# A change to a kernel

A Trainium2 kernel in raw Bass. Each change is traced through the code before it is run; then its result is given, and at the end why.

## The inputs

From the reference program:

~~~python
kernel_name = 'mk_adaln_attn_ffn_d1_seqx_r4_95f5b3'
~~~

The reference program's inputs, by name, type and shape:

~~~text
x: float32 [64, 64, 256]
condB_deltat: float32 [64]
itok_B_0_2: int32 [64]
L0_cond_amplitudes: float32 [64]
L0_cond_frequencies: float32 [64]
L0_attn_W_qkv: float32 [768, 256]
L0_attn_W_o: float32 [256, 256]
L0_attn_log_gamma: float32 [16]
L0_cond2_W1: float32 [256, 64]
L0_cond2_b1: float32 [64]
L0_cond2_v: float32 [64]
L0_ffn_clip_x: float32 [1]
L0_ffn_clip_down: float32 [1]
L0_ffn_w_gate: float32 [704, 256]
L0_ffn_w_up: float32 [704, 256]
L0_ffn_w_down: float32 [256, 704]
~~~

## The kernel

This version passes the check below. Parts that the changes do not touch are left out, as marked.

~~~python
from contextlib import ExitStack
import numpy as np
import concourse.bass as bass
from concourse import mybir
ALU = mybir.AluOpType
ACT = mybir.ActivationFunctionType
AX = mybir.AxisListType
F32 = mybir.dt.float32
F32R = mybir.dt.float32r
BF16 = mybir.dt.bfloat16
I32 = mybir.dt.int32
I8 = mybir.dt.int8
RMAX = bass.bass_isa.ReduceOp.max
P = 128
B, S, D = 64, 64, 256
NH, DK = 16, 16
NA = 64
NI = 704
TOK = B * S
DC = D // P
HC = NH // DC
HW = D // 2
PP = 4
TG = PP * P
G = TOK // TG
NPAIR = TOK // P
IC = -(-NI // P)
LAST = IC - 1
IH = NI - LAST * P
TB = 1024
NB = TOK // TB
U = 2 * LAST + 1
V = LAST + 1
LENT, LENT_LAST = (3,), (0, 3)
TURN = [2 * i for i in range(LAST)] + [U - 1] + [2 * i + 1 for i in range(LAST)]
T_HALF = LAST + 1
T_LENT = (3, 4, 5)
QMAX = 127.0
LN_EPS = 1e-5
NEG = 1e30
TWO_PI = 2.0 * np.pi
PI_1 = 6.28125
PI_2 = float(np.float32(np.floor((TWO_PI - PI_1) * 2**20) / 2**20))
PI_3 = TWO_PI - PI_1 - PI_2
ROUND = 1.5 * 2.0**23
RSQRT_SEED = float(0x5F3759DF)
NEWTON = 3
def build(nc, x, x_t, deltat, kinds, amp, freq, w_qkv_t, w_o_t, log_gamma, w1, b1, v, clip_x, clip_down, w_gate, w_up, w_down, out):
    x_g = x.rearrange("b s d -> (b s) d").rearrange("(g p q) d -> g q p d", p=PP, q=P)
    out_c = out.rearrange("b s d -> (b s) d").rearrange("(n k q) d -> n q k d", k=2, q=P)
    xt_g = x_t.rearrange("(c p) (g t) -> g p c t", p=P, t=TG)
    cs_dram = nc.dram_tensor("cs_dram", [2, TOK], F32).ap()
    x1_dram = nc.dram_tensor("x1_dram", [TOK, D], F32).ap()
    x1_g = x1_dram.rearrange("(g p q) d -> g q p d", p=PP, q=P)
    x1_c = x1_dram.rearrange("(n k q) d -> n q k d", k=2, q=P)
    with ExitStack() as ctx:
        def sb(name, shape, dt=F32):
            return ctx.enter_context(nc.sbuf_tensor(name, shape, dt))
        def sem(name):
            return ctx.enter_context(nc.semaphore(name))
        psum = ctx.enter_context(nc.psum_tensor("psum", [P, 8 * 512], F32))
        bank = [psum[:, 512 * i:512 * i + 512] for i in range(8)]
        arena = sb("arena", [P, NB * U * 512])
        at = [0]
        def carve(n):
            at[0] += n
            return arena[:, at[0] - n:at[0]]
        qblk = carve(DC * HC * TG).rearrange("p (c h t) -> p c h t", c=DC, h=HC)
        vpad = carve(PP * 2 * 512).rearrange("p (n b k) -> p n b k", n=PP, b=2)
        dec = carve(4 * 512).rearrange("p (i k) -> p i k", i=4)
        kT = carve(DC * TG).rearrange("p (c t) -> p c t", c=DC)
        ksq = carve(DC * TG).rearrange("p (c k) -> p c k", c=DC)
        xres, x1 = (carve(PP * D).rearrange("p (n d) -> p n d", n=PP) for _ in range(2))
        xrot_flat = carve(DC * TG)
        xrot = xrot_flat.rearrange("p (n d) -> p n d", n=PP)
        xrotT = xrot_flat.rearrange("p (c t) -> p c t", c=DC)
        sm, ex = (carve(PP * S).rearrange("p (n l) -> p n l", n=PP) for _ in range(2))
        pT = carve(TG)
        tanhT = carve(TG // 2)
        pblk = carve(PP * P).rearrange("p (n j) -> p n j", n=PP)
        mask_t = carve(PP * S).rearrange("p (n l) -> p n l", n=PP)
        rot_flat = carve(2 * TG)
        rot = rot_flat.rearrange("p (r n d) -> p r n d", r=2, n=PP)
        rotT = rot_flat.rearrange("p (r t) -> p r t", r=2)
        hid = arena[:, :].rearrange("p (n k) -> p n k", k=512)
        def span(v):
            return 1024 if v < LAST else 512
        def hid_step(n, v):
            return arena[:, bass.ds(512 * (U * n + 2 * v), span(v))]
        hid_q = arena[:, :].bitcast(BF16).rearrange("p (n k) -> p n k", k=1024)
        pooled = sb("pooled", [P, DC * TOK])
        pooledT = pooled[:, :].rearrange("p (c t) -> p c t", c=DC)
        at_raw = [0]
        def raw(rows, cols, dt=F32):
            n = rows * cols * (1 if dt == I8 else 4) // 4
            at_raw[0] += n
            return pooled[:, at_raw[0] - n:at_raw[0]].bitcast(dt).rearrange("p (r d) -> p r d", r=rows)
        raw_qkv, raw_o = raw(DC, 3 * D), raw(DC, D)
        raw_gu, raw_d = [raw(IC, D) for _ in range(2)], raw(DC, NI)
# ... lines 100 to 112 left out
        xinT = xin[:, :, :].rearrange("p n d -> p (n d)").rearrange("p (c t) -> p c t", c=DC)
        cs_rows = sb("cs_rows", [P, 2, TG])
        cs_T = sb("cs_T", [2 * NPAIR, P])
        wT, wT_lo = sb("wT", [P, 3, DC, D], F32R), sb("wT_lo", [P, 3, DC, D], F32R)
        woT, woT_lo = sb("woT", [P, DC, D], F32R), sb("woT_lo", [P, DC, D], F32R)
        yT, yT_lo = sb("yT", [P, 2, D], F32R), sb("yT_lo", [P, 2, D], F32R)
        xT, xT_lo = sb("xT", [P, DC, TG], F32R), sb("xT_lo", [P, DC, TG], F32R)
        x1T = sb("x1T", [P, DC, TG])
        w1_sb = sb("w1_sb", [P, DC, NA])
        b1_col = sb("b1_col", [P, 1])
# ... lines 123 to 126 left out
        dT = sb("dT", [P, IC + 1, D], BF16)
        d_row = sb("d_row", [P, D])
        d_diag = sb("d_diag", [P, DC, P])
        ident = sb("ident", [P, P])
# ... lines 131 to 154 left out
        p_max = sb("p_max", [P, DC * G])
# ... lines 156 to 168 left out
        h_sc = sb("h_sc", [P, 8])
        k_col = sb("k_col", [P, IC])
        h8 = silu[:, :, :].rearrange("p u k -> p (u k)").bitcast(I8)[:, 0:U * 512].rearrange("p (u k) -> p u k", k=512)
# ... lines 172 to 196 left out
        s_sub, ex_ok, p_ok, p_tr, pT_ok, pl_mm, pl_cp, pl_ok = (sem(n) for n in ("s_sub", "ex_ok", "p_ok", "p_tr", "pT_ok", "pl_mm", "pl_cp", "pl_ok"))
        gu_int, gu_tr, gu_ok, d_int, d_tr, dT_ok, dg_ok = (
            sem(n) for n in ("gu_int", "gu_tr", "gu_ok", "d_int", "d_tr", "dT_ok", "dg_ok"))
# ... lines 200 to 203 left out
        h80_ok = sem("h80_ok")
# ... lines 205 to 209 left out
        TRIG, SMALL = 16 * 3, 16 * 8
        S_SEQ = [(0, 0), (1, 0), (0, 1), (1, 1), (2, 0), (2, 1), (3, 0), (3, 1)]
        S_SLOT = [0, 1, 2, 3, 0, 2, 1, 3]
        S_BANK = [7, 6, 4, 5]
        S_LAST = [max(i for i, (q, _) in enumerate(S_SEQ) if q == p) for p in range(PP)]
        def gate_bank(v):
            return psum[:, 2048 * (v % 2):2048 * (v % 2) + span(v)]
        def up_bank(v):
            return psum[:, 2048 * (v % 2) + 1024:2048 * (v % 2) + 1024 + span(v)]
        def is_lent(v, last):
            return v in (LENT_LAST if last else LENT)
        def own(n, v, last):
            return (V - len(LENT)) * n + sum(not is_lent(w, last) for w in range(v)) + 1
        def lent(n, v, last):
            return len(LENT) * n + sum(is_lent(w, last) for w in range(v)) + 1
        def made(engine, n, v, last):
            if is_lent(v, last):
                engine.wait_ge(hl_ok, lent(n, v, last))
            else:
                engine.wait_ge(h_ok, own(n, v, last))
        def before(n, v, last):
            return (n, v - 2, last) if v >= 2 else (n - 1, v + V - 2, False)
        @block.sync
        def _(sp):
# ... lines 234 to 254 left out
            sp.dma_start(xres[:, :, :], x_g[0]).then_inc(xres_in, 16)
            def rows(g):
                sp.wait_ge(rot_done, g)
                sp.dma_start(xinT, xt_g[g]).then_inc(xin_in, 16)
            def cosines(g):
                for k in range(2):
                    sp.dma_start(cs_rows[:, k, :], cs_dram[k, bass.ds(TG * g, TG)].partition_broadcast(P)).then_inc(cs_in, 16)
            def residuals(g):
                sp.wait_ge(x1_done, PP * g)
                sp.dma_start(x1_g[g - 1], x1[:, :, :]).then_inc(x1_out, 16)
                sp.dma_start(xres[:, :, :], x_g[g]).then_inc(xres_in, 16)
# ... lines 266 to 293 left out
        def _(pool):
            count = [0]
            def link(ins):
                count[0] += 1
                ins.then_inc(pool_c, 1)
                pool.wait_ge(pool_c, count[0])
            pool.memset(ident[:, :], 0.0).then_inc(pool_c, 1)
            pool.memset(hmask[:, :], 1.0).then_inc(pool_c, 1)
            pool.memset(bmask[:, :], 0.0).then_inc(pool_c, 1)
# ... lines 303 to 324 left out
            def split_q(g):
                pool.wait_ge(qa_ok, g + 1)
                pool.tensor_tensor(qblk[:, 0, 0, :], q_a, hmask[:, 0:1].to_broadcast([P, TG]), ALU.mult).then_inc(q0_ok, 1)
                for h in range(1, HC - 1):
                    pool.tensor_scalar(qblk[:, 0, h, :], q_a, hmask[:, h:h + 1], 1.0, ALU.mult, ALU.mult).then_inc(q0_ok, 1)
# ... lines 330 to 344 left out
            def low_x(g):
                for k in range(DC):
                    pool.wait_ge(xT_ok, DC * g + k + 1)
                    pool.tensor_tensor(xT_lo[:, k, :], xrotT[:, k, :], xT[:, k, :].bitcast(F32), ALU.subtract).then_inc(xl_ok, 1)
            def allowed(c, first=False):
                def by_kind(k):
                    return kind_g[:, k, :].unsqueeze(2).to_broadcast([P, PP, S])
                def cols(k):
                    return base[:, k, :].unsqueeze(1).to_broadcast([P, PP, S])
                pool.tensor_copy(kind_g[:, :, :], kind[:, :, bass.ds(PP * c, PP)]).then_inc(mask_c, 1)
                if not first:
                    pool.wait_ge(s_sub, c)
# ... lines 357 to 399 left out
            def multiply(n, last):
                for v in range(V):
                    if is_lent(v, last):
                        pool.wait_ge(up_ok, lent(n, v, last))
                        pool.tensor_tensor(hid_step(n, v), up[:, 0:span(v)], silu_2[:, v % 2, 0:span(v)], ALU.mult).then_inc(hl_ok, 1)
# ... lines 405 to 407 left out
            pool.wait_ge(hm_ok, 1)
            pool.partition_all_reduce(h_sc[:, 1:2], h_sc[:, 0:1], P, RMAX).then_inc(hm_all, 1)
            def add_up(n, tiles):
                for j in tiles:
                    pool.wait_ge(x1_in_ok[j], 16 * n + 16)
                    pool.wait_ge(sc_ok, 4 * n + j + 1)
                    pool.tensor_tensor(fin[:, j, :, :], fin[:, j, :, :], x1_in[:, j, :, :], ALU.add).then_inc(fin_ok[j], 1)
# ... lines 415 to 418 left out
        def _(act):
# ... lines 420 to 431 left out
            def link(ins):
                count[0] += 1
                ins.then_inc(act_c, 1)
                act.wait_ge(act_c, count[0])
            def integers(raw, ints_8, ints, inv, signal):
                for r in range(raw.shape[1]):
                    ins = act.activation(ints_8[:, r, :], raw[:, r, :], ACT.Identity, scale=inv[:, r:r + 1])
                link(ins)
                act.activation(ints, ints_8, ACT.Copy).then_inc(signal, 1)
            def up_weights():
                for c in range(DC):
                    act.wait_ge(gu_tr, DC + c + 1)
                    o = bank[6 + c][:, :].bitcast(BF16)
                    act.activation(gT[1][:, c, :], o[:, 0:NI], ACT.Copy).then_inc(gu_ok, 1)
                    for b in range(2):
                        act.activation(gT5[1][:, c, b, IH * b:IH * b + IH], o[:, LAST * P:NI], ACT.Copy).then_inc(gu_ok, 1)
            def down_weights():
                act.wait_ge(d_tr, 1)
                act.activation(dT[:, 0:4, :], bank[0][:, :].bitcast(BF16), ACT.Copy).then_inc(dT_ok, 1)
                last_rows = bank[3][:, :].bitcast(BF16)
                act.activation(dT[:, 4, :], last_rows[:, 0:D], ACT.Copy).then_inc(dT_ok, 1)
                for b in range(2):
                    half = slice(IH * b, IH * b + IH)
                    act.activation(dT[half, LAST + b, :], last_rows[half, D:2 * D], ACT.Copy).then_inc(dT_ok, 1)
                act.activation(d_row[:, :], bank[3][:, D:2 * D], ACT.Copy).then_inc(dT_ok, 1)
            def body(g, attn, cond, first=False, more=True):
                c = g - 1
# ... lines 459 to 465 left out
                def k_copies(k):
                    act.wait_ge(k_mm, DC * g + k + 1)
                    act.activation(ksq[:, k, :], bank[6 + k][:, :], ACT.Square).then_inc(ksq_ok, 1)
                    act.activation(kT[:, k, :], bank[6 + k][:, :], ACT.Copy).then_inc(kT_ok, 1)
                def q_copy():
                    act.wait_ge(q_mm, DC * g + 1)
                    act.activation(q_a, bank[4][:, :], ACT.Copy).then_inc(qa_ok, 1)
# ... lines 473 to 476 left out
                if cond:
                    act.wait_ge(x1T_tr, DC * c + 1)
                    act.activation(x1T[:, 0, :], bank[2][:, :], ACT.Copy).then_inc(x1T0_ok, 1)
                if not attn:
                    up_weights()
                if attn:
                    k_copies(1)
                if attn:
                    if not first:
                        q_copy()
                    act.wait_ge(qa_ok, g + 1)
# ... lines 488 to 491 left out
                if cond:
                    act.wait_ge(w1_mm, c + 1)
                    act.activation(tanhT, bank[2][:, 0:TG // 2], ACT.Tanh, bias=b1_col[:, 0:1]).then_inc(tanh_ok, 1)
                if attn:
                    for h in range(HC // 2, HC):
                        act.activation(qblk[:, 1, h, :], bank[5][:, :], ACT.Identity, scale=hmask[:, h:h + 1]).then_inc(q1_ok, 1)
                if cond:
                    act.wait_ge(s_sub, c + 1)
                    act.activation(ex[:, :, :], sm[:, :, :], ACT.Exp).then_inc(ex_ok, 1)
                if not attn:
                    down_weights()
                def y_copy(p):
                    act.wait_ge(y_mm, PP * g + p + 1)
                    act.activation(yT[:, p % 2, :], bank[3 if p % 2 == 0 else 0][:, 0:D], ACT.Copy).then_inc(yT_ok, 1)
                if first:
                    act.wait_ge(cs_tr, 1)
                    act.activation(cs_T[:, :], bank[2][0:2 * NPAIR, 0:P], ACT.Copy).then_inc(csT_ok, 1)
                    act.wait_ge(ld_small, SMALL)
                    act.activation(clip_s[:, 0, :], clip[:, :], ACT.Exp, scale=-1.0).then_inc(lg_exp, 1)
                    act.wait_ge(g_sc_ok[1], 1)
                    integers(raw_gu[1], gu_8[1], gu_ints[1], g_inv[:, 1, :], gu_int)
                if attn:
                    y_copy(0)
                if cond:
                    act.wait_ge(p_tr, c + 1)
                    act.activation(pT, bank[2][:, :], ACT.Copy).then_inc(pT_ok, 1)
                if first:
                    act.wait_ge(d_sc_ok, 1)
                    integers(raw_d, d_8, d_ints[:, :, :], d_amax[:, 1, :], d_int)
                if attn:
                    y_copy(1)
                if first:
                    act.wait_ge(g_sc_ok[0], 1)
                    integers(raw_gu[0], gu_8[0], gu_ints[0], g_inv[:, 0, :], gu_int)
                if cond:
                    for k in range(DC):
                        act.wait_ge(pl_mm, DC * c + k + 1)
                        act.activation(pooledT[:, k, bass.ds(TG * c, TG)], bank[2 - k][:, :], ACT.Copy).then_inc(pl_cp, 1)
                def next_x():
                    act.wait_ge(rot_done, g + 2)
                    act.wait_ge(v_mm, 2 * g + 2)
                    for k in range(DC):
                        act.activation(xT[:, k, :], xrotT[:, k, :], ACT.Copy).then_inc(xT_ok, 1)
                if attn and more and not first:
                    next_x()
                if attn:
                    y_copy(2)
                    y_copy(3)
                if first:
                    next_x()
            act.wait_ge(consts, 1)
            body(0, True, False, True)
            with act.Fori(1, G - 1) as g:
                body(g, True, True)
            body(G - 1, True, True, more=False)
            body(G, False, True)
            def round_rows(i, k):
                act.activation(q8[:, k, :].rearrange("p (c t) -> p c t", c=DC), pooledT[:, :, bass.ds(512 * i, 512)],
                               ACT.Identity, scale=x_sc[:, 4:5]).then_inc(q8_ok, 1)
            def widen_rows(i, k):
                act.wait_ge(q8_ok, i)
                act.activation(xq[:, :, bass.ds(512 * i, 512)], q8[:, k, :].rearrange("p (c t) -> p c t", c=DC),
                               ACT.Copy).then_inc(xq_ok, 1)
            act.activation(silu[:, 0, 0:1], f_col[:, :], ACT.Silu)
            act.wait_ge(xs_ok, 1)
            round_rows(1, 1)
            widen_rows(1, 1)
            def gates(n, first, last):
                for v in range(V):
                    act.wait_ge(g_mm, V * n + v + 1)
                    if not (first and v < 2):
                        made(act, *before(n, v, last))
                    act.activation(silu_2[:, v % 2, 0:span(v)], gate_bank(v), ACT.Silu, scale=gu_x[:, 0, v:v + 1]).then_inc(silu_ok, 1)
                    if is_lent(v, last):
                        act.wait_ge(u_mm, V * n + v + 1)
                        if not (first and v == LENT[0]):
                            act.wait_ge(hl_ok, lent(n, v, last) - 1)
                        act.activation(up[:, 0:span(v)], up_bank(v), ACT.Copy).then_inc(up_ok, 1)
                    if not last:
                        if v == 0:
                            if first:
# ... lines 573 to 585 left out
            def squeeze_ends(n):
                for r, u in enumerate(TURN):
                    if n == 0 and r in T_LENT:
                        continue
                    if n:
                        act.wait_ge(hq_ok, U + V * (n - 2) + r // 2 + 1)
                    act.activation(h8[:, r, :], hid[:, U * n + u, :], ACT.Identity, scale=k_col[:, u // 2:u // 2 + 1]).then_inc(h8_ok, 1)
            def squeeze(n):
                for v in range(V):
                    act.wait_ge(hq_ok, U + V * (n - 2) + v + 1)
                    act.activation(h8_flat[:, 1024 * v:1024 * v + span(v)], hid_step(n, v), ACT.Identity,
                                   scale=k_col[:, v:v + 1]).then_inc(h8_ok, 1)
            squeeze_ends(0)
            with act.Fori(1, NB - 1) as n:
                squeeze(n)
            squeeze_ends(NB - 1)
        @block.tensor
        def _(pe):
            pe.wait_ge(consts, 1)
            def parts(o, n, hi, lo, w_hi, w_lo, low_ready, signal, stationary_w):
                def mm(w, x, k, start=False, stop=False):
                    return pe.matmul(o, w(k), x(k), start=start, stop=stop) if stationary_w else pe.matmul(o, x(k), w(k), start=start, stop=stop)
                for k in range(n):
                    mm(w_hi, hi, k, start=(k == 0))
                    mm(w_lo, hi, k)
                low_ready()
                for k in range(n):
                    last = mm(w_hi, lo, k, stop=(k == n - 1))
                if signal is not None:
                    last.then_inc(signal, 1)
            def scores(g, i):
# ... lines 617 to 631 left out
            def values(g, p):
                pe.wait_ge(v_ok, 2 * PP * g + 2 * p + 2)
                pe.wait_ge(dec_done, 2 * PP * g + S_LAST[p] + 1)
                if p >= 2:
                    pe.wait_ge(yl_ok, PP * g + p - 1)
                y = bank[3 if p % 2 == 0 else 0]
                for c in range(DC):
                    slot = S_SLOT[S_SEQ.index((p, c))]
# ... lines 640 to 648 left out
            def project(g, p, cond):
                pe.wait_ge(yT_ok, PP * g + p + 1)
                if p == 0:
                    if cond:
                        pe.wait_ge(pl_cp, DC * g)
                    else:
                        pe.wait_ge(v_ok, 2 * PP * g + 2 * PP)
                if p >= 2:
                    pe.wait_ge(x1_done, PP * g + p - 1)
                o = bank[1 + p % 2]
                parts(o[:, 0:D], DC, lambda c: yT[:, p % 2, c * P:c * P + P], lambda c: yT_lo[:, p % 2, c * P:c * P + P],
                      lambda c: woT[:, c, :], lambda c: woT_lo[:, c, :], lambda: pe.wait_ge(yl_ok, PP * g + p + 1), o_mm, False)
            def pool_rows(c, k):
                o = bank[2 - k]
                for p in range(PP):
                    last = pe.matmul(o[:, p * P:p * P + P], x1[:, p, k * P:k * P + P], pT[:, p * P:p * P + P], start=True, stop=True)
                last.then_inc(pl_mm, 1)
            def keep_clock(times, o, w, rows):
                for _ in range(times):
                    pe.matmul(o, w[:, :], rows, start=True, stop=True)
            def gate_up_weights():
                pe.wait_ge(dec_done, 2 * PP * G)
                for i in range(2):
                    pe.wait_ge(gu_int, 2)
                    for c in range(DC):
                        o = bank[4 + 2 * i + c][:, :].bitcast(BF16)
                        for k in range(IC):
                            n = P if k < LAST else IH
                            last = pe.transpose(o[:, k * P:k * P + n], gu_ints[i][0:n, k, c * P:c * P + P], identb[0:n, 0:n])
                        last.then_inc(gu_tr, 1)
            def down_weights():
                pe.wait_ge(yl_ok, PP * G)
                pe.wait_ge(x1T1_ok, G)
                pe.wait_ge(d_int, 1)
                for k in range(IC):
                    n = P if k < LAST else IH
                    o = bank[0 if k < 4 else 3][:, :].bitcast(BF16)
                    for c in range(DC):
                        a = (k % 4) * D + c * P
                        pe.transpose(o[0:n, a:a + P], d_ints[:, c, k * P:k * P + n], identb[:, :])
                        if k == LAST:
                            pe.transpose(o[IH:2 * IH, a:a + P], d_ints[:, c, k * P:k * P + n], identb[:, :])
                pe.wait_ge(dg_ok, 1)
                pe.matmul(bank[3][:, D:2 * D], ones[:, :], d_diag[:, :, :], start=True, stop=True).then_inc(d_tr, 1)
            def body(g, attn, cond, first):
                c = g - 1
                if not attn:
                    gate_up_weights()
                if first:
                    keep_clock(18, bank[7][:, 0:P], ident, ident[:, :])
                    for k, half in enumerate((rot_left, rot_done)):
                        pe.wait_ge(half, 1)
                        for p in range(PP):
                            last = pe.transpose(bank[k][:, p * P:p * P + P], xrot[:, p, k * P:k * P + P], ident[:, :])
                        last.then_inc(xT_tr, 1)
                def x1_rows():
                    pe.wait_ge(x1_done, PP * c + PP)
                    for k in range(DC):
                        for p in range(PP):
                            last = pe.transpose(bank[2 + k][:, p * P:p * P + P], x1[:, p, k * P:k * P + P], ident[:, :])
                        last.then_inc(x1T_tr, 1)
                if not attn:
                    x1_rows()
                def low_x():
                    pe.wait_ge(xl_ok, DC * g + DC)
                def rows_and_low_x():
                    x1_rows()
                    low_x()
                def project_x(o, s, j, signal, low_ready=low_x):
                    cols = slice(j * P, j * P + P)
                    parts(o, DC, lambda k: xT[:, k, :], lambda k: xT_lo[:, k, :], lambda k: wT[:, s, k, cols],
                          lambda k: wT_lo[:, s, k, cols], low_ready, signal, True)
                if first:
                    pe.wait_ge(xT_ok, DC)
                    pe.wait_ge(wl_ok, 1)
                    for j in range(DC):
                        project_x(bank[4 + j][:, :], 0, j, q_mm)
                    pe.wait_ge(wk_ok, 2)
                    for j in range(DC):
                        project_x(bank[6 + j][:, :], 1, j, k_mm)
                elif attn:
                    pe.wait_ge(dec_done, 2 * PP * g)
                    pe.wait_ge(xT_ok, DC * g + DC)
                    project_x(bank[6][:, :], 1, 0, k_mm, rows_and_low_x)
                    project_x(bank[7][:, :], 1, 1, k_mm)
                    project_x(bank[4][:, :], 0, 0, q_mm)
                if attn:
                    if not first:
                        pe.wait_ge(yl_ok, PP * g)
                        pe.wait_ge(x1_done, PP * g)
                    for k in range(DC):
                        pe.wait_ge(ksq_ok, DC * g + k + 1)
                        for p in range(PP):
                            last = pe.transpose(bank[k][:, p * P:p * P + P], ksq[:, k, p * P:p * P + P], ident[:, :])
                        last.then_inc(kn_tr, 1)
                    if not first:
                        project_x(bank[5][:, :], 0, 1, q_mm)
                if cond:
# ... lines 747 to 749 left out
                    for k in range(DC):
                        for h in range(2):
                            last = pe.matmul(bank[2][NA * h:NA * h + NA, 0:TG // 2], w1_sb[:, k, :], x1T[:, k, TG // 2 * h:TG // 2 * (h + 1)],
                                             start=(k == 0), stop=(k == DC - 1))
                    last.then_inc(w1_mm, 1)
                if attn:
                    if first:
                        pe.wait_ge(wl_ok, 3)
                    for j in range(2):
                        pe.wait_ge(var_ok, DC * g + j + 1)
                        for p in range(2 * j, 2 * j + 2):
                            tokens = slice(p * P, p * P + P)
                            parts(bank[j][:, (p % 2) * D:(p % 2) * D + D], DC, lambda k: xT[:, k, tokens], lambda k: xT_lo[:, k, tokens],
                                  lambda k: wT[:, 2, k, :], lambda k: wT_lo[:, 2, k, :], lambda: None,
                                  v_mm if p % 2 else None, False)
                if cond:
                    pe.wait_ge(v_rep_ok, 2)
# ... lines 767 to 772 left out
                    last.then_inc(sv_mm, 1)
                if not attn:
                    down_weights()
                    keep_clock(8, bank[1], identb, gu_ints[0][:, 0:2, :])
                if attn:
                    for i in range(4):
                        scores(g, i)
                if first:
                    pe.wait_ge(cs_ok, 2)
                    pe.transpose(bank[2][0:2 * NPAIR, 0:P], cs[:, :, :].rearrange("p k n -> p (k n)"), ident[:, :]).then_inc(cs_tr, 1)
                if attn:
                    values(g, 0)
# ... lines 785 to 816 left out
            def products(n, first, last):
                for v in range(V):
                    for i, done in ((0, g_mm), (1, u_mm)):
                        o = gate_bank(v) if i == 0 else up_bank(v)
                        if first and v == 0 and i == 0:
                            pe.wait_ge(pl_cp, DC * G)
                            pe.wait_ge(gu_ok, 12)
                            pe.wait_ge(xq0_ok, 1)
# ... lines 825 to 851 left out
            def down(n, first, ends):
                for j in range(4):
                    if ends and j % 2 == 0:
                        pe.wait_ge(hq_ok, (0 if first else U + V * (n - 1)) + (T_HALF if j == 0 else U))
                    elif j == 0:
                        pe.wait_ge(hq_ok, U + V * n)
# ... lines 858 to 870 left out
            pe.wait_ge(silu_ok, V * NB)
            pe.wait_ge(dT_ok, 5)
            down(0, True, True)
            with pe.Fori(1, NB - 1) as n:
# ... lines 875 to 877 left out
        def _(dve):
            count = [0]
            def link(ins):
                count[0] += 1
                ins.then_inc(dve_c, 1)
                dve.wait_ge(dve_c, count[0])
# ... lines 884 to 889 left out
            dve.wait_ge(ld_lg, 16)
            dve.tensor_scalar(lg[:, 4, :], lg[:, 0, :], -1.0, None, ALU.mult).then_inc(lg_abs, 1)
            dve.wait_ge(lg_abs, 1)
            dve.tensor_tensor(lg[:, 1, :], lg[:, 4, :], lg[:, 0, :], ALU.max).then_inc(lg_abs, 1)
            dve.wait_ge(lg_exp, 1)
            dve.tensor_scalar(lg[:, 2, :], lg[:, 2, :], 1.0, None, ALU.add).then_inc(lg_one, 1)
            link(dve.tensor_scalar(lg[:, 1, :], lg[:, 0, :], 0.0, None, ALU.min))
            dve.wait_ge(consts, 1)
            dve.tensor_scalar(steps[:, :], steps[:, :], 0.0, None, ALU.max).then_inc(lg_ok, 1)
            dve.wait_ge(ld_trig, TRIG)
            for b in range(2):
# ... lines 901 to 910 left out
            link(dve.tensor_tensor(ang[:, 3, :], ang[:, 3, :], ang[:, 2, :], ALU.min))
            dve.tensor_scalar(ang[:, 3, :], ang[:, 3, :], np.pi / 2, None, ALU.add).then_inc(ang_ok, 1)
            dve.wait_ge(lg_ln, 1)
            dve.tensor_tensor(lg[:, 4, :], lg[:, 1, :], lg[:, 3, :], ALU.subtract).then_inc(lg_ok, 1)
# ... lines 915 to 930 left out
            def low_weights(i, w, hi, lo):
                dve.wait_ge(w_ok, i + 1)
                dve.tensor_tensor(lo, w, hi.bitcast(F32), ALU.subtract).then_inc(wl_ok, 1)
# ... lines 934 to 949 left out
            def gate_weights():
                for c in range(DC):
                    dve.wait_ge(gu_tr, c + 1)
                    o = bank[4 + c][:, :].bitcast(BF16)
                    dve.tensor_copy(gT[0][:, c, :], o[:, 0:NI]).then_inc(gu_ok, 1)
                    for b in range(2):
                        dve.tensor_copy(gT5[0][:, c, b, IH * b:IH * b + IH], o[:, LAST * P:NI]).then_inc(gu_ok, 1)
            low_weights(1, raw_qkv[:, :, 2 * D:3 * D], wT[:, 2, :, :], wT_lo[:, 2, :, :])
            low_weights(2, raw_o, woT[:, :, :], woT_lo[:, :, :])
            def scales(raw, amax, inv, signal):
                link(dve.tensor_reduce(amax, raw, AX.X, ALU.max, apply_absolute_value=True))
                link(dve.tensor_scalar(amax, amax, 1.0 / QMAX, None, ALU.mult))
                dve.reciprocal(inv, amax).then_inc(signal, 1)
            def gu_scales(i):
                dve.wait_ge(ld_gu[i], 16 * 3)
                scales(raw_gu[i], g_sc[:, i, :], g_inv[:, i, :], g_sc_ok[i])
            def down_scales():
                dve.wait_ge(ld_d, 16)
                scales(raw_d, d_amax[:, 0, :], d_amax[:, 1, :], d_sc_ok)
                dve.wait_ge(d_sc_ok, 1)
                dve.tensor_scalar(d_diag[:, 0, :], ident[:, :], d_amax[:, 0, 0:1], None, ALU.mult)
                dve.tensor_scalar(d_diag[:, 1, :], ident[:, :], d_amax[:, 0, 1:2], None, ALU.mult).then_inc(dg_ok, 1)
            gu_scales(1)
            dve.wait_ge(zeros, 1)
            def decays(g, lo, hi):
                for i in range(lo, hi):
                    dve.wait_ge(s_mm, 2 * PP * g + i + 1)
                    c = S_SEQ[i][1]
                    dve.tensor_tensor(dec[:, S_SLOT[i], :], bank[S_BANK[i % 4]][:, :], decay[:, c * HC:c * HC + HC, :],
                                      ALU.mult).then_inc(dec_done, 1)
            def residual(g, p, first):
                dve.wait_ge(o_mm, PP * g + p + 1)
                if p == 0:
                    dve.wait_ge(xres_in, 16 * g + 16)
                    if not first:
                        dve.wait_ge(x1_out, 16 * g)
                dve.tensor_tensor(x1[:, p, :], bank[1 + p % 2][:, 0:D], xres[:, p, :], ALU.add).then_inc(x1_done, 1)
            def low_y(g, p):
                dve.wait_ge(yT_ok, PP * g + p + 1)
                y = bank[3 if p % 2 == 0 else 0]
                dve.tensor_tensor(yT_lo[:, p % 2, :], y[:, 0:D], yT[:, p % 2, :].bitcast(F32), ALU.subtract).then_inc(yl_ok, 1)
            def kind_flags():
                dve.wait_ge(ld_small, SMALL)
                for b in range(2):
                    ins = dve.tensor_copy(kind[S * b:S * b + S, 0, :], kind_i[S * b:S * b + S, :, b])
                link(ins)
                dve.tensor_scalar(kind[:, 1, :], kind[:, 0, :], 1.0, None, ALU.is_equal).then_inc(kinds_f, 1)
                dve.wait_ge(kinds_f, 1)
                dve.tensor_scalar(kind[:, 0, :], kind[:, 0, :], 0.0, None, ALU.is_equal).then_inc(kinds_f, 1)
            def pooling_setup():
                for h in range(2):
                    rows = slice(NA * h, NA * h + NA)
                    dve.tensor_scalar(v_rep[rows, h, :], ones[rows, 0:S], v_col[rows, 0:1], None, ALU.mult).then_inc(v_rep_ok, 1)
                dve.tensor_copy(identb[:, :], ident[:, :]).then_inc(dve_c, 1)
                count[0] += 1
            A_LINKS = 1 + 2 + 3 * NEWTON + 2
            C_LINKS = 7
            def body(g, attn, cond, first):
                c = g - 1
                done = [0, 0]
                def step(ins):
                    done[0] += 1
                    ins.then_inc(attn_c, 1)
                    dve.wait_ge(attn_c, A_LINKS * g + done[0])
                def cstep(ins):
                    done[1] += 1
                    ins.then_inc(cond_c, 1)
                    dve.wait_ge(cond_c, C_LINKS * c + done[1])
                if cond:
                    dve.wait_ge(x1T_tr, DC * c + DC)
                    dve.tensor_copy(x1T[:, 1, :], bank[3][:, :]).then_inc(x1T1_ok, 1)
                if not attn:
                    gate_weights()
                if cond:
                    dve.wait_ge(masks_on, c + 1)
                    cstep(dve.tensor_reduce(cnt[:, :], mask, AX.X, ALU.add))
                    dve.tensor_scalar(mask, mask, -1.0, NEG, ALU.add, ALU.mult).then_inc(cond_c, 1)
                    done[1] += 1
                if attn:
                    for k in range(DC):
                        dve.wait_ge(kn_tr, DC * g + k + 1)
                        dve.tensor_reduce(var[:, k, :, :].rearrange("p n h -> p (n h)"),
                                          bank[k][:, :].rearrange("p (m d) -> p m d", d=DK), AX.X, ALU.add).then_inc(var_ok, 1)
                    dve.wait_ge(var_ok, DC * g + DC)
                    flat = var[:, :, :, :].rearrange("p c n h -> p (c n h)")
                    ve, y, t = newton[:, 0, :], newton[:, 1, :], newton[:, 2, :]
                    step(dve.tensor_scalar(ve, flat, 1.0 / DK, LN_EPS, ALU.mult, ALU.add))
                    step(dve.tensor_scalar(seed[:, 0, :], ve.bitcast(I32), 1, None, ALU.logical_shift_right))
                    step(dve.tensor_scalar(y.bitcast(I32), seed[:, 0, :], -1.0, RSQRT_SEED, ALU.mult, ALU.add))
                    for n in range(NEWTON):
# ... lines 1040 to 1042 left out
                    for b in range(2):
                        step(dve.tensor_scalar(rs_b[:, b, :, :].rearrange("p n (c h) -> p n c h", c=DC),
                                               y.rearrange("p (c n h) -> p n c h", c=DC, n=PP), bmask[:, b:b + 1], None, ALU.mult))
                def scale_v(p):
                    dve.wait_ge(v_mm, 2 * g + p // 2 + 1)
                    rows = bank[p // 2][:, (p % 2) * D:(p % 2) * D + D].rearrange("q (n o d) -> q n o d", o=2, d=DK)
                    for b in range(2):
                        slots = vpad[:, p, b, :].rearrange("q (n s d) -> q n s d", s=4, d=DK)[:, :, 0:4:3, :]
                        norm = rs_b[:, b, p, :].rearrange("q (n o) -> q n o", o=2).unsqueeze(3).to_broadcast([P, NH // 2, 2, DK])
                        dve.tensor_tensor(slots, rows, norm, ALU.mult).then_inc(v_ok, 1)
                if attn:
                    scale_v(0)
                if cond:
                    dve.wait_ge(sv_mm, c + 1)
                    dve.wait_ge(cond_c, C_LINKS * c + 2)
                    cstep(dve.tensor_tensor(sm[:, :, :], bank[2][:, 0:PP * S].rearrange("p (n l) -> p n l", l=S),
                                            mask, ALU.add))
                    cstep(dve.tensor_reduce(sm_c[:, 0, :], sm[:, :, :], AX.X, ALU.max))
                    dve.tensor_tensor(sm[:, :, :], sm[:, :, :], sm_c[:, 0, :].unsqueeze(2).to_broadcast([P, PP, S]),
                                      ALU.subtract).then_inc(s_sub, 1)
                if attn:
                    if first:
                        dve.wait_ge(dec_ok, 2)
                    decays(g, 0, 3)
                    scale_v(1)
                if first:
                    down_scales()
                if cond:
                    dve.wait_ge(ex_ok, c + 1)
                    cstep(dve.tensor_reduce(sm_c[:, 1, :], ex[:, :, :], AX.X, ALU.add))
                    cstep(dve.tensor_tensor(sm_c[:, 2, :], sm_c[:, 1, :], cnt[:, :], ALU.mult))
                    cstep(dve.reciprocal(sm_c[:, 3, :], sm_c[:, 2, :]))
                    for b in range(2):
                        half = slice(S * b, S * b + S)
                        dve.tensor_tensor(pblk[half, :, half], ex[half, :, :], sm_c[half, 3, :].unsqueeze(2).to_broadcast([S, PP, S]),
                                          ALU.mult).then_inc(p_ok, 1)
                if attn:
                    decays(g, 3, 4)
                    scale_v(2)
                    scale_v(3)
                if first:
                    gu_scales(0)
                if attn:
                    decays(g, 4, 6)
                    low_y(g, 0)
                    low_y(g, 1)
                    decays(g, 6, 8)
                    residual(g, 0, first)
                if first:
                    kind_flags()
                    pooling_setup()
                if cond:
                    for k in range(DC):
                        dve.wait_ge(pl_cp, DC * c + k + 1)
                        dve.tensor_reduce(p_max[:, bass.ds(DC * c + k, 1)], pooledT[:, k, bass.ds(TG * c, TG)], AX.X, ALU.max,
                                          apply_absolute_value=True).then_inc(pl_ok, 1)
                if attn:
                    low_y(g, 2)
                    residual(g, 1, first)
                    low_y(g, 3)
                    residual(g, 2, first)
                if first:
                    for k in range(DC):
                        dve.wait_ge(xT_ok, DC + k + 1)
                        dve.tensor_tensor(xT_lo[:, k, :], xrotT[:, k, :], xT[:, k, :].bitcast(F32), ALU.subtract).then_inc(xl_ok, 1)
                if attn:
                    residual(g, 3, first)
                assert done[0] in (0, A_LINKS) and done[1] in (0, C_LINKS)
            body(0, True, False, True)
            dve.wait_ge(lg_exp, 2)
            link(dve.tensor_scalar(clip_s[:, 1, :], clip_s[:, 0, :], 1.0, QMAX, ALU.add, ALU.mult))
            link(dve.reciprocal(clip_s[:, 2, :], clip_s[:, 1, :]))
            with dve.Fori(1, G) as g:
                body(g, True, True, False)
            body(G, False, True, False)
            dve.wait_ge(pl_ok, DC * G)
            dve.tensor_reduce(x_sc[:, 0:1], p_max[:, :], AX.X, ALU.max).then_inc(xm_ok, 1)
            dve.wait_ge(xm_all, 1)
            link(dve.tensor_tensor(x_sc[:, 3:4], x_sc[:, 1:2], clip_s[:, 2, 0:1], ALU.mult))
            link(dve.reciprocal(x_sc[:, 4:5], x_sc[:, 3:4]))
            dve.tensor_scalar(gu_x[:, :, :], g_sc[:, :, :], x_sc[:, 3:4], None, ALU.mult).then_inc(xs_ok, 1)
            dve.wait_ge(x1_out, 16 * G)
            half_0 = q8[:, 0, :].rearrange("p (c t) -> p c t", c=DC)
            link(dve.tensor_scalar(half_0, pooledT[:, :, 0:512], x_sc[:, 4:5], None, ALU.mult))
            dve.tensor_copy(xq[:, :, 0:512], half_0).then_inc(xq0_ok, 1)
            def largest(n, v, last):
                made(dve, n, v, last)
                dve.tensor_reduce(h_max[:, bass.ds(n, 1), v:v + 1], hid_step(n, v), AX.X, ALU.max,
                                  apply_absolute_value=True).then_inc(hm_done, 1)
            def hidden(n, last):
                for v in range(V):
                    if not is_lent(v, last):
                        dve.wait_ge(silu_ok, V * n + v + 1)
                        dve.wait_ge(u_mm, V * n + v + 1)
                        dve.tensor_tensor(hid_step(n, v), up_bank(v), silu_2[:, v % 2, 0:span(v)], ALU.mult).then_inc(h_ok, 1)
                    for w in (v - 2, v - 1):
                        if w >= 0 and w == v - (2 if is_lent(w, last) else 1):
                            largest(n, w, last)
                largest(n, V - 1, last)
            with dve.Fori(0, NB - 1) as n:
                hidden(n, False)
            hidden(NB - 1, True)
            dve.wait_ge(hm_done, NB * V)
            link(dve.tensor_tensor(h_max[:, :, :], h_max[:, :, :], gu_x[:, 1, :].unsqueeze(1).to_broadcast([P, NB, V]), ALU.mult))
            dve.tensor_reduce(h_sc[:, 0:1], h_max[:, :, :].rearrange("p n v -> p (n v)"), AX.X, ALU.max).then_inc(hm_ok, 1)
            dve.wait_ge(hm_all, 1)
            link(dve.tensor_tensor(h_sc[:, 3:4], h_sc[:, 1:2], clip_s[:, 2, 1:2], ALU.mult))
            link(dve.reciprocal(h_sc[:, 4:5], h_sc[:, 3:4]))
            dve.tensor_scalar(k_col[:, :], gu_x[:, 1, :], h_sc[:, 4:5], None, ALU.mult).then_inc(hs_ok, 1)
            dve.wait_ge(hs_ok, 1)
            for r in T_LENT:
                u = TURN[r]
                dve.tensor_scalar(h8[:, r, :], hid[:, u, :], k_col[:, u // 2:u // 2 + 1], None, ALU.mult).then_inc(h80_ok, 1)
            dve.wait_ge(dT_ok, 5)
            link(dve.tensor_scalar(d_row[:, :], d_row[:, :], h_sc[:, 3:4], None, ALU.mult))
            def widen_ends(n, lo, hi):
                for r in range(lo, hi):
                    if n == 0 and r in T_LENT:
                        dve.wait_ge(h80_ok, T_LENT.index(r) + 1)
                    elif n == 0:
                        dve.wait_ge(h8_ok, r + 1 - sum(q < r for q in T_LENT))
                    else:
                        dve.wait_ge(h8_ok, U - len(T_LENT) + V * (n - 1) + r + 1)
                    dve.tensor_copy(hid_q[:, U * n + TURN[r], 0:512], h8[:, r, :]).then_inc(hq_ok, 1)
            def widen(n, lo, hi):
                for v in range(lo, hi):
                    m = span(v) // 512
                    dve.wait_ge(h8_ok, U - len(T_LENT) + V * (n - 1) + v + 1)
                    dve.tensor_copy(hid_q[:, bass.ds(U * n + 2 * v, m), 0:512], h8[:, 2 * v:2 * v + m, :]).then_inc(hq_ok, 1)
            def scale(n, tiles, first=False, last=False):
                for j in tiles:
                    dve.wait_ge(d_mm, 4 * n + j + 1)
                    if not first:
                        dve.wait_ge(out_ok[j], 16 * n)
                    dve.tensor_tensor(fin[:, j, :, :], bank[j][:, :].rearrange("p (k d) -> p k d", k=2),
                                      d_row[:, :].unsqueeze(1).to_broadcast([P, 2, D]), ALU.mult).then_inc(sc_ok, 1)
                    if last and j % 2:
                        dve.wait_ge(sc_ok, 4 * n + j + 1)
                        dve.wait_ge(x1_in_ok[j], 16 * n + 16)
                        dve.tensor_tensor(fin[:, j, :, :], fin[:, j, :, :], x1_in[:, j, :, :], ALU.add).then_inc(fin_ok[j], 1)
            def tiles(n, parts, step, first=False):
                for j in range(4):
                    step(n + 1, parts[j], parts[j + 1])
                    scale(n, (j,), first)
            STEP_PARTS, END_PARTS = (0, 2, 4, 5, V), (0, 3, 6, 8, U)
            widen_ends(0, 0, U)
            tiles(0, STEP_PARTS, widen, True)
            with dve.Fori(1, NB - 2) as n:
                tiles(n, STEP_PARTS, widen)
            tiles(NB - 2, END_PARTS, widen_ends)
            scale(NB - 1, range(4), False, True)
_INS = {"x": "x", "x_t": "x", "deltat": "condB_deltat", "kinds": "itok_B_0_2", "amp": "L0_cond_amplitudes", "freq": "L0_cond_frequencies",
        "w_qkv_t": "L0_attn_W_qkv", "w_o_t": "L0_attn_W_o", "log_gamma": "L0_attn_log_gamma", "w1": "L0_cond2_W1",
        "b1": "L0_cond2_b1", "v": "L0_cond2_v", "clip_x": "L0_ffn_clip_x", "clip_down": "L0_ffn_clip_down",
        "w_gate": "L0_ffn_w_gate", "w_up": "L0_ffn_w_up", "w_down": "L0_ffn_w_down"}
def kernel(**inputs):
    import numpy as _np
    import concourse.bacc as _bacc
    from concourse import mybir as _mybir
    from concourse.bass_utils import run_bass_kernel_spmd as _run
    nc = _bacc.Bacc("TRN2", target_bir_lowering=False, num_devices=1)
    arrays, args = {}, {}
    for arg, name in _INS.items():
        a = _np.asarray(inputs[name])
        a = _np.ascontiguousarray(a.reshape(-1, a.shape[-1]).T if arg.endswith("_t") else a)
        arrays[f"in_{arg}"] = a
        args[arg] = nc.dram_tensor(f"in_{arg}", a.shape, _mybir.dt.from_np(a.dtype), kind="ExternalInput").ap()
    args["out"] = nc.dram_tensor("out_0", (B, S, D), F32, kind="ExternalOutput").ap()
    build(nc, **args)
    r = _run(nc, [arrays], core_ids=[0])
    return r.results[0]["out_0"]
~~~

## The check

Each version is built for the chip and then run in the instruction-level simulator with its race detector on. The run must end, and the outputs must be finite and agree with the reference within bounds. A version can fail by a data race, a semaphore race, a deadlock, NaN or inf, wrong values, a read of memory that it has not written, or a refusal by the build. The simulator fills memory that was never written with NaN and refuses most reads of bytes that still belong to an earlier tile.

## Change 1, to the kernel above

~~~diff
--- before.py
+++ after.py
@@ -34,7 +34,7 @@
 LENT, LENT_LAST = (3,), (0, 3)
 TURN = [2 * i for i in range(LAST)] + [U - 1] + [2 * i + 1 for i in range(LAST)]
 T_HALF = LAST + 1
-T_LENT = (3, 4, 5)
+T_LENT = (3, 4, 5, 10)
 QMAX = 127.0
 LN_EPS = 1e-5
 NEG = 1e30
@@ -526,6 +526,8 @@
                 if cond:
                     for k in range(DC):
                         act.wait_ge(pl_mm, DC * c + k + 1)
+                        if not attn:
+                            act.wait_ge(pl_ok, DC * c + k + 1)
                         act.activation(pooledT[:, k, bass.ds(TG * c, TG)], bank[2 - k][:, :], ACT.Copy).then_inc(pl_cp, 1)
                 def next_x():
                     act.wait_ge(rot_done, g + 2)
@@ -695,7 +697,7 @@
                 if not attn:
                     gate_up_weights()
                 if first:
-                    keep_clock(18, bank[7][:, 0:P], ident, ident[:, :])
+                    keep_clock(16, bank[7][:, 0:P], ident, ident[:, :])
                     for k, half in enumerate((rot_left, rot_done)):
                         pe.wait_ge(half, 1)
                         for p in range(PP):
@@ -1093,20 +1095,23 @@
                     pooling_setup()
                 if cond:
                     for k in range(DC):
-                        dve.wait_ge(pl_cp, DC * c + k + 1)
-                        dve.tensor_reduce(p_max[:, bass.ds(DC * c + k, 1)], pooledT[:, k, bass.ds(TG * c, TG)], AX.X, ALU.max,
+                        if attn:
+                            dve.wait_ge(pl_cp, DC * c + k + 1)
+                        else:
+                            dve.wait_ge(pl_mm, DC * c + k + 1)
+                        rows = pooledT[:, k, bass.ds(TG * c, TG)] if attn else bank[2 - k][:, :]
+                        dve.tensor_reduce(p_max[:, bass.ds(DC * c + k, 1)], rows, AX.X, ALU.max,
                                           apply_absolute_value=True).then_inc(pl_ok, 1)
                 if attn:
                     low_y(g, 2)
                     residual(g, 1, first)
                     low_y(g, 3)
                     residual(g, 2, first)
+                    residual(g, 3, first)
                 if first:
                     for k in range(DC):
                         dve.wait_ge(xT_ok, DC + k + 1)
                         dve.tensor_tensor(xT_lo[:, k, :], xrotT[:, k, :], xT[:, k, :].bitcast(F32), ALU.subtract).then_inc(xl_ok, 1)
-                if attn:
-                    residual(g, 3, first)
                 assert done[0] in (0, A_LINKS) and done[1] in (0, C_LINKS)
             body(0, True, False, True)
             dve.wait_ge(lg_exp, 2)
@@ -1150,11 +1155,11 @@
             link(dve.reciprocal(h_sc[:, 4:5], h_sc[:, 3:4]))
             dve.tensor_scalar(k_col[:, :], gu_x[:, 1, :], h_sc[:, 4:5], None, ALU.mult).then_inc(hs_ok, 1)
             dve.wait_ge(hs_ok, 1)
-            for r in T_LENT:
-                u = TURN[r]
-                dve.tensor_scalar(h8[:, r, :], hid[:, u, :], k_col[:, u // 2:u // 2 + 1], None, ALU.mult).then_inc(h80_ok, 1)
-            dve.wait_ge(dT_ok, 5)
-            link(dve.tensor_scalar(d_row[:, :], d_row[:, :], h_sc[:, 3:4], None, ALU.mult))
+            def squeeze(turns):
+                for r in turns:
+                    u = TURN[r]
+                    dve.tensor_scalar(h8[:, r, :], hid[:, u, :], k_col[:, u // 2:u // 2 + 1], None, ALU.mult).then_inc(h80_ok, 1)
+            squeeze([r for r in T_LENT if r < T_HALF])
             def widen_ends(n, lo, hi):
                 for r in range(lo, hi):
                     if n == 0 and r in T_LENT:
@@ -1185,7 +1190,11 @@
                     step(n + 1, parts[j], parts[j + 1])
                     scale(n, (j,), first)
             STEP_PARTS, END_PARTS = (0, 2, 4, 5, V), (0, 3, 6, 8, U)
-            widen_ends(0, 0, U)
+            widen_ends(0, 0, T_HALF)
+            dve.wait_ge(dT_ok, 5)
+            link(dve.tensor_scalar(d_row[:, :], d_row[:, :], h_sc[:, 3:4], None, ALU.mult))
+            squeeze([r for r in T_LENT if r >= T_HALF])
+            widen_ends(0, T_HALF, U)
             tiles(0, STEP_PARTS, widen, True)
             with dve.Fori(1, NB - 2) as n:
                 tiles(n, STEP_PARTS, widen)
~~~

### Trace

1. The hunks, in order.
- `T_LENT` gains 10. This touches `h8`, `h80_ok`, `h8_ok`, `hq_ok` and every `len(T_LENT)`.
- ACT `body`, `not attn` only: `act.wait_ge(pl_ok, DC * c + k + 1)` is added before the `pooledT` copy out of banks 2 and 1.
- PE `keep_clock` goes from 18 to 16 matmuls on bank 7.
- DVE `p_max` reduction, `not attn` only: it waits on `pl_mm` and reads `bank[2 - k]` instead of `pooledT`.
- `residual(g, 3, first)` moves ahead of the first body's `xT_lo` subtractions.
- The DVE `T_LENT` loop becomes `squeeze(turns)`, and the `d_row` scaling moves below it.
- `widen_ends(0, 0, U)` is split at `T_HALF`, with the `d_row` link and the r = 10 squeeze between the two parts.

2. Constants: IC = 6, LAST = 5, U = 11, V = 6, NB = 4, G = 8, DC = 2. `TURN` = [0,2,4,6,8,10,1,3,5,7,9], so r = 10 is hid row 9 and `k_col` column 4. `T_HALF` = 6.

3. Do the `h8_ok` counts still match? In `squeeze_ends(0)` ACT skips r = 3, 4, 5, 10, leaving seven increments for r = 0, 1, 2, 6, 7, 8, 9. The waits `r + 1 - sum(q < r for q in T_LENT)` give 1, 2, 3 for r = 0..2 and 4, 5, 6, 7 for r = 6..9. For n = 1, `widen` waits `U - len(T_LENT) + V * 0 + v + 1` = 8 + v, which follows the seven. For n = 3, `widen_ends` waits 7 + 12 + r + 1, so 20 up to 30. ACT's total is 7 + 12 + 11 = 30. The counts agree.

4. `h80_ok`: `squeeze` over r < 6 issues r = 3, 4, 5 and brings it to 1..3; `widen_ends(0, 0, 6)` waits 1, 2, 3. The second call issues r = 10 and brings it to 4; `widen_ends(0, 6, 11)` waits `T_LENT.index(10) + 1` = 4, after that instruction on the same queue. No wait precedes its own increment, and DVE alone increments it.

5. Does the new write to `h8[:, 10, :]` collide? Those bytes lie in `silu`. DVE reaches the squeeze after `hm_all`, after `hm_done` = NB * V, and each `largest` passed `made`, so the products that read `silu` on DVE (`h_ok`) and Pool (`hl_ok`) have completed. ACT no longer writes slot 10 for n = 0. Its next write there is `squeeze(1)`, v = 5, behind `hq_ok` >= 11 - 6 + 6 = 11, which is every n = 0 widening. v = 4 covers slots 8, 9 behind 10. This pair is ordered.

6. The source `hid[:, 9, :]` is `hid_step(0, 4)`, complete by step 5's waits. It is overwritten only by `hid_q[:, 9, 0:512]` in widening r = 10, behind `h80_ok` >= 4. Earlier widenings write rows 0, 2, 4, 6, 8, 10 and 1, 3, 5, 7. `k_col` is finished by `dve.wait_ge(hs_ok, 1)`.

7. `d_row`: still behind `dT_ok` 5 (ACT gives 1 + 1 + 2 + 1 long before), still a `link`, and still before the first `scale` in `tiles(0, ...)`. `h_sc[:, 3:4]` was linked earlier. The number of `link` calls and their relative order stay the same, so `dve_c` counts hold. PE's `down(0, True, True)` waits `hq_ok` 6 and then 11, and DVE needs nothing from `down` until after 11, so the split creates no cycle.

8. Residual move, g = 0. `residual(0, 3)` needs `o_mm` 4. `project(0, 3)` needs `yT_ok` 4, `yl_ok` 4 (from `low_y(0, 3)`, ahead on DVE) and `x1_done` 2. Could PE want `xl_ok` 3 or 4 first? `rows_and_low_x` calls `x1_rows`, which waits `x1_done` 4, before `low_x`; so the projection must precede the `xl_ok` wait, and `x1_done` 4 now arrives sooner. Part of the PE body is left out, but this order follows from the printed waits.

9. The delayed `xT_lo` writes still wait `xT_ok` 3 and 4, given by `next_x` after `v_mm` 2, so PE has finished with the old `xT_lo`. Pool's next `low_x` needs `xT_ok` 5, behind `v_mm` 4, which follows PE's `xl_ok` 4 wait. The two incrementers of `xl_ok` remain ordered.

10. Last pooling, c = 7. PE: `pool_rows` fills bank 2 and bank 1, giving `pl_mm` 15 and 16. DVE: waits 15, reduces bank 2 into `p_max` column 14, `pl_ok` 15; then 16, bank 1, column 15. ACT: waits `pl_ok` 15 before reading bank 2, and 16 before bank 1. The Trainium skill's page on PSUM says that two engines on one bank and quadrant collide even when both only read; the added ACT wait serialises exactly that pair. PE writing bank 1 while DVE reads bank 2 is a different bank.

11. Can ACT and DVE wait on each other? DVE here needs only `pl_mm`, which PE gives after `pT_ok`, ahead of this ACT wait. Earlier bodies supply `pl_ok` 14. No cycle appears. The operand is fp32 PSUM, [P, 512] to [P, 1], on VectorE, which may read PSUM; the copy is fp32, so the maxima are identical.

12. When may PE overwrite banks 1 and 2? `products` waits `pl_cp` 16. Each such increment is an ACT copy behind `pl_ok`, hence behind the DVE read. The lines between are partly left out; the old ACT reads needed the same protection until `pl_cp`.

13. A removed wait: DVE no longer sees `pl_cp` 15 and 16, so `xs_ok` no longer implies that ACT's last `pooledT` copies have landed. Who reads columns 3584..4095? DVE's `half_0` reads 0..511, covered by `pl_cp` 2 in the c = 0 body. ACT's `round_rows(1, 1)` reads 512..1023, whose copies were seen by DVE as `pl_cp` 4 before `xs_ok`. Later rounding sits in `gates`, partly left out, after `act.wait_ge(g_mm, V * n + v + 1)`; the first `g_mm` follows PE's `pl_cp` 16. The lost edge is replaced there.

14. `keep_clock` writes scratch in bank 7 with fewer repeats; nothing printed reads that result, and K projections start that bank afresh.

15. Forecast: a pass. The riskiest new access is DVE's PSUM read of banks 2 and 1 beside ACT's copy, closed by `act.wait_ge(pl_ok, DC * c + k + 1)`; next is the dropped `pl_cp` edge, closed by `pe.wait_ge(pl_cp, DC * G)` ahead of `g_mm`. The remaining doubt lies in unseen lines.

Verdict before the run: it passes the check (chance of passing: 91 in 100).

### Result

The version passed the check.

## Why change 1 passed

A near version failed with a data race:

~~~text
PsumBankConflict: PSUM bank conflict (core 0): Activation READ(psum) and the earlier DVE READ(psum) both use PSUM bank 2, partitions 0-31, and nothing orders them: the earlier instruction is DVE instruction #492 and engine Activation is only synchronized with DVE instructions through #491.
Prior Instruction I-2875 : DVE TensorReduce wait:S[pl_mm]>=15 out=[dt.float32@p_max_set+14:[[16, 128], [1, 1]]] in=[dt.float32@psum_set+1024:[[4096, 128], [1, 512]]] op=AluOpType.max axis=AxisListType.X apply_absolute_value=True  update:S[pl_ok]++1
[cut]
~~~

From that version to this one:

~~~diff
--- before.py
+++ after.py
@@ -527,4 +527,6 @@
                     for k in range(DC):
                         act.wait_ge(pl_mm, DC * c + k + 1)
+                        if not attn:
+                            act.wait_ge(pl_ok, DC * c + k + 1)
                         act.activation(pooledT[:, k, bass.ds(TG * c, TG)], bank[2 - k][:, :], ACT.Copy).then_inc(pl_cp, 1)
                 def next_x():
~~~

The riskiest place is the last pooling pass, `body(G, False, True)`, where c = 7. Before the change DVE waited on `pl_cp` and reduced `pooledT` in SBUF, so ACT alone read the bank. Now DVE waits only `pl_mm` and reduces `bank[2 - k]`, the bank that ACT copies after the same `pl_mm` value.

The rule comes from the Trainium skill's PSUM page and from the message: two engines may not touch one PSUM bank and quadrant at once, read against read included.

The line that keeps it is `act.wait_ge(pl_ok, DC * c + k + 1)`. For k = 0 ACT waits for `pl_ok` 15, which DVE's bank 2 reduction gives on completion; for k = 1 it waits for 16 before bank 1.

The near version differs only by lacking that wait. Its message names DVE TensorReduce I-2875, `S[pl_mm]>=15`, input at psum+1024 (bank 2), output `p_max` column 14, against an Activation read of bank 2. Activation was synchronized with DVE only through #491, one short of #492. The same conflict on bank 1 is likely but not run.

No cycle arises in the printed lines: this DVE reduction waits for `pl_mm`, no longer for `pl_cp`. `pe.wait_ge(pl_cp, DC * G)` then keeps `products` behind both reads.

The trace in hindsight. Step 10 decided it, naming the exact pair and the closing wait; the near run confirms that the wait is needed. Step 12 is false as worded: "Each such increment is an ACT copy behind pl_ok" holds for increments 15 and 16 only, since the wait stands under `if not attn`; the first 14 are not. Reaching 16 still needs both, so its conclusion stands.

The other counts recompute: `h8_ok` 7 + 12 + 11 = 30, `h80_ok` 4, `hq_ok` 11 before slot 10 is rewritten.

Steps 8, 11, 12 and 13 leaned partly on left-out PE or ACT lines, step 11 on `pl_mm` following `pT_ok`. The pass settles those doubts for the simulator's check, not for the chip.

To carry over. When a reduction is moved from an SBUF copy to the PSUM bank that another engine still copies out, check that a semaphore orders the two reads, because two reads of one bank and quadrant conflict too; then check which waits followed from the dropped edge.
